# A change to a kernel

A Trainium2 kernel in raw Bass. Each change is traced through the code before it is run; then its result is given, and at the end why.

## The inputs

The reference program's inputs, by name, type and shape:

~~~text
x: float32 [128, 64, 128]
ctx_1024: float32 [128, 64, 128]
mask_1x1xSxS2_if1: int32 [1, 1, 64, 64]
mask_BxS2_if1: int32 [128, 64]
g_xattn: float32 [4]
g_ffn: float32 [4]
L0_xattn_Wq: float32 [128, 128]
L0_xattn_Wk: float32 [128, 128]
L0_xattn_Wv: float32 [128, 128]
L0_xattn_Wp: float32 [128, 128]
L0_xattn_bp: float32 [128]
L0_ffn_ln_gamma: float32 [128]
L0_ffn_ln_beta: float32 [128]
L0_ffn_router_w: float32 [8, 128]
L0_ffn_gate_up_w: float32 [8, 768, 128]
L0_ffn_down_w: float32 [8, 128, 384]
L0_ffn_shared_gate_up_w: float32 [256, 128]
L0_ffn_shared_down_w: float32 [128, 128]
L1_xattn_Wq: float32 [128, 128]
L1_xattn_bq: float32 [128]
L1_xattn_Wk: float32 [128, 128]
L1_xattn_bk: float32 [128]
L1_xattn_Wv: float32 [128, 128]
L1_xattn_bv: float32 [128]
L1_xattn_Wo: float32 [128, 128]
L1_xattn_bo: float32 [128]
L1_ffn_gate_w: float32 [8, 128]
L1_ffn_gate_b: float32 [8]
L1_ffn_rms_w: float32 [8]
L1_ffn_w1: float32 [8, 128, 256]
L1_ffn_b1: float32 [8, 256]
L1_ffn_w2: float32 [8, 256, 128]
L1_ffn_b2: float32 [8, 128]
L2_xattn_w_q: float32 [128, 128]
L2_xattn_w_k: float32 [128, 128]
L2_xattn_w_v: float32 [128, 128]
L2_xattn_w_o: float32 [128, 128]
L2_ffn_weight: float32 [128, 128]
L2_ffn_bias: float32 [128]
L3_xattn_Wq: float32 [16, 128, 8]
L3_xattn_bq: float32 [16, 8]
L3_xattn_Wk: float32 [16, 128, 8]
L3_xattn_bk: float32 [16, 8]
L3_xattn_Wv: float32 [16, 128, 8]
L3_xattn_bv: float32 [16, 8]
L3_xattn_Wo: float32 [128, 128]
L3_xattn_bo: float32 [128]
L3_ffn_router_w: float32 [8, 128]
L3_ffn_w1: float32 [8, 512, 128]
L3_ffn_b1: float32 [8, 512]
L3_ffn_w2: float32 [8, 128, 512]
L3_ffn_b2: float32 [8, 128]
~~~

## The kernel

This version passes the check below. Parts that the changes do not touch are left out, as marked.

~~~python
from contextlib import ExitStack
import numpy as np
import concourse.bass as bass
from concourse import mybir
F32 = mybir.dt.float32
F16 = mybir.dt.float16
BF16 = mybir.dt.bfloat16
F8 = mybir.dt.float8e4
I32 = mybir.dt.int32
ALU = mybir.AluOpType
ACT = mybir.ActivationFunctionType
AX = mybir.AxisListType.X
P = 128
BATCH, SEQ, D = 128, 64, 128
H, DH = 16, 8
TOK = BATCH * SEQ
TILES = TOK // P
LT = 4
CW = LT * P
CHUNKS = TILES // LT
NP = CHUNKS + 1
NK = CHUNKS + 2
NS = TILES + 2
NT = TILES + 1
PAIRS = H // 2
E = 8
EPS = 1e-5
NEG = 1e30
ATTN_SCALE = 1.0 / float(np.sqrt(np.float32(DH)))
GROUPS = {1: [2 * E]}
K0 = 4
N_CONST = 19
N_INIT = 17
# ... lines 34 to 39 stand in the diff
NG = TILES // GT
REGION = TOK + 256
SLOT = 256
NB = 2 * TOK // SLOT + E
XROWS = E * (REGION + SLOT)
YROWS = 2 * TOK + 2 * E * SLOT
# ... lines 46 to 50 left out
def program(nc, a, out):
    xg = nc.dram_tensor("xg", (XROWS, XW), F32, kind="Internal").ap()
    yg = nc.dram_tensor("yg", (YROWS, D), F32, kind="Internal").ap()
    with ExitStack() as ctx:
        def sb(name, shape, dt=F32):
            return ctx.enter_context(nc.sbuf_tensor(name, shape, dt))
# ... lines 57 to 59 left out
        def sem(name):
            sems[name] = ctx.enter_context(nc.semaphore(name))
            return sems[name]
        x_sb = sb("x_sb", [P, (TILES + LT) * D])
        work = sb("work", [P, 4096])
        sc = work[:, 0:2048].rearrange("p (b h k) -> p b h k", b=2, h=H)
        pT = work[:, 2048:4096].rearrange("p (b n) -> p b n", b=2)
# ... lines 67 to 80 left out
        xn = sb("xn", [P, LT, D])
        xT = sb("xT", [P, 2, CW])
        qT = sb("qT", [P, 2, CW])
        kT = sb("kT", [P, CW])
        kv_rot = sb("kv_rot", [P, CW])
        v32 = sb("v32", [P, CW])
        v2 = sb("v2", [P, 2, 2 * LT, 256])
        ones2 = sb("ones2", [P, 2, 32])
        gbo = sb("gbo", [P, D])
# ... lines 90 to 95 stand in the diff
        cosv = sb("cosv", [P, SEQ])
        sinv = sb("sinv", [P, SEQ])
        vec = sb("vec", [P, 24])
        rows = sb("rows", [1, 4, D])
        ones = sb("ones", [E, P])
        tg = sb("tg", [P, 8])
        st = sb("st", [P, LT, 6])
        mv = sb("mv", [P, LT, 2])
        ve = sb("ve", [P, LT])
        rstd = sb("rstd", [P, LT])
# ... lines 106 to 132 left out
        tokc = sb("tokc", [P, TILES])
# ... lines 134 to 160 left out
        psO = psum("psO", 512)
        psY = psum("psY", 512)
# ... lines 163 to 165 left out
        psG = [psO, psY]
        psB = [(psS, psO), (psT, psQ)]
        const_in, x_in, kexp_in = map(sem, ("const_in", "x_in", "kexp_in"))
        ctx_in = [sem("ctx_in0"), sem("ctx_in1")]
        watt_in, wffn_in, mask_in, out_done, x_rest = map(sem, ("watt_in", "wffn_in", "mask_in", "out_done", "x_rest"))
        init, setup, wq_ok, phase_done = map(sem, ("init", "setup", "wq_ok", "phase_done"))
        ln_mv, ln_eps, ln_rstd, ln_xn = map(sem, ("ln_mv", "ln_eps", "ln_rstd", "ln_xn"))
        xt_ps, xt_sb = map(sem, ("xt_ps", "xt_sb"))
        q_ps, q_ev, rope1, kt_ok, v_ok = map(sem, ("q_ps", "q_ev", "rope1", "kt_ok", "v_ok"))
# ... lines 175 to 180 stand in the diff
        FF = {}
        for n in (1,):
            FF[n] = {k: sem(f"{k}{n}") for k in ("up_ps", "act_ok", "dn_ps", "g_done", "r_ps", "r_seq", "r_act", "r_exp")}
# ... lines 184 to 199 stand in the diff
        CREDITED = [pt_ok, s_sub, t_ps, pv_ps, at_sb, y_ps, x_up, s_ps,
                    f_ps, f16_ok, fb_ok, q16_ok, x_f]
        for n in FF:
            CREDITED += [FF[n][k] for k in ("dn_ps", "g_done", "act_ok", "up_ps")]
        def val(i, u, per, plus):
            return per * u + plus if i is None else i * (2 * per) + (per * u + plus)
# ... lines 206 to 208 left out
        def xs(i, u, t, n=1):
            if i is None:
                return x_sb[:, (u * LT + t) * D:(u * LT + t + n) * D]
            return x_sb[:, bass.ds(i * (2 * CW) + (u * LT + t) * D, n * D)]
        def ctx_count(lay, i, u):
            n = 16 * (lay * (10 - u % 2) + u // 2 + 1)
            return n if i is None else i * 16 + n
        def v_ready(e, lay, i, u):
            if lay == 0:
                e.wait_ge(v_ok, val(i, u, 1, 1))
            else:
# ... lines 220 to 225 stand in the diff
            return ap.rearrange("p (a b) -> p a b", a=n)
        block = ctx.enter_context(nc.Block())
        @block.sync
        def _(sp):
            nconst = [0]
            def load(dst, src, s=const_in, **kw):
                sp.dma_start(dst, src, **kw).then_inc(s, 16)
                nconst[0] += s is const_in
            x_tiles = x_sb[:, 0:TILES * D].rearrange("p (t d) -> p t d", d=D)
            x_dram = a["x"].rearrange("(t p) d -> p t d", p=P)
            load(x_tiles[:, 0:LT, :], x_dram[:, 0:LT, :], x_in)
            for dst, name in ((ident, "ident"), (cosk, "cosk"), (sink, "sink"), (cosv, "cosv"), (sinv, "sinv"),
# ... lines 238 to 242 left out
            load(rbc[:, :, :], a["rbc"].broadcast_to([P, 4, E]))
            load(bias2[:, :], a["L2_bias"].broadcast_to([P, D]))
            load(wqs[:, 0, :], a["L2_w"])
            load(tri[:, :], a["tri"])
            load(tcon[:, :], a["tcon"].broadcast_to([P, 32 + NB + E * E]))
            load(tokc[:, :], a["tokc"])
            load(tg[:, :], a["gates"].broadcast_to([P, 8]))
# ... lines 250 to 253 left out
            def attention(lay):
# ... lines 255 to 257 left out
                def ctx_load(i, u):
                    if i is None:
# ... lines 260 to 266 left out
                def spread_k(i, u):
# ... lines 268 to 272 left out
                    for h in range(H):
                        sp.dma_start(kexp[DH * h:DH * h + DH, b, h % PAIRS, :], kT[DH * h:DH * h + DH, :]).then_inc(kexp_in, 16)
                def masks(i, u):
                    at = slice(u * LT, u * LT + LT) if i is None else bass.ds(sp.snap(i * (2 * LT) + u * LT), LT)
                    sp.wait_ge(m_ok, val(i, u, 1, 1))
                    for b in range(2):
                        src = a["mask_bk"][:, b, at, :]
                        sp.dma_start(m_int[:, b, :, :], src.broadcast_to([P, LT, SEQ])).then_inc(mask_in, 16)
                def y_load(i, u):
                    m = MO[0]
                    if i is None:
                        src = yg[u * 2 * CW:(u + 1) * 2 * CW, :]
                        if u >= 2:
                            sp.wait_ge(m["c_ok"], u - 1)
                    else:
                        src = yg[bass.ds(sp.snap(i * (4 * CW) + u * 2 * CW), 2 * CW), :]
                        sp.wait_ge(m["c_ok"], val(i, u, 1, -1))
# ... lines 290 to 320 left out
                sp.wait_ge(kexp_in, 16 * H * NK * (lay + 1))
# ... lines 322 to 325 left out
            def experts(lay):
                m = MO[lay]
                sp.wait_ge(m["tab"], 1)
                for x in range(E):
                    row = sp.value_load(padrow[0:1, x:x + 1], min_val=0, max_val=XROWS - SLOT)
                    sp.dma_start(xg[bass.ds(row, SLOT), :], a["pads"][x * SLOT:(x + 1) * SLOT, :]).then_inc(pad_done, 16)
                sp.wait_ge(pad_done, 16 * E * (1 + lay // 3))
                if lay == 0:
                    sp.wait_ge(m["sc_done"], 16 * 2 * TILES)
                else:
                    for k in range(4):
                        sp.wait_ge(m[f"sd{k}"], 16 * 2 * GT * (NG // 4))
                def rows_in(j):
                    b = j % WBUF
                    if j >= WBUF:
                        sp.wait_ge(m["t_ps"], j - WBUF + 1)
                        sp.wait_ge(m["row"], 4 * (j - WBUF + 1))
                    row = sp.value_load(table[0:1, j, 0:1], min_val=0, max_val=XROWS - SLOT)
                    sp.dma_start(xin[:, b, :, :], xg[bass.ds(row, SLOT), :].rearrange("(t p) d -> p t d", p=P))                        .then_inc(m[f"xl{b}"], 16)
                for j in range(NB):
                    rows_in(j)
            def results_in():
                m = MO[3]
                for u in range(CHUNKS):
                    if u >= 4:
                        sp.wait_ge(m["c_ok"], u - 3)
# ... lines 352 to 370 left out
        def _(pool):
            e = pool
            for s in CREDITED:
                e.sem_inc(s, K0)
# ... lines 375 to 470 left out
            def attention_routed(lay):
# ... lines 472 to 475 left out
                    e.tensor_scalar(mrstd[:, 0, b:b + LT], mmv[:, b:b + LT, 1], EPS, None, ALU.add).then_inc(m["ve"], 1)
# ... lines 477 to 479 left out
                def scatter(k):
                    g, c, t0 = k // 8, k // 4 % 2, 2 * (k % 4)
                    if k % 8 == 0:
                        e.wait_ge(m["seq"], MSTEPS[lay] * (g + 1))
                    for t in range(t0, t0 + 2):
                        e.indirect_dma_start(
                            out=xg, out_offset=bass.IndirectOffsetOnAxis(ap=posi[:, g, c, t:t + 1], axis=0),
                            in_=ring[g % 4][:, t, :], in_offset=None, bounds_check=XROWS - 1)\
                            .then_inc(m[f"sd{g % 4}"], 16)
                def behind_weighing(u, s):
                    k = 4 * (u - 6) + s - 3
                    if k >= 0:
                        e.wait_ge(pv_ps, K0 + lay * TILES + u * LT + s + 1)
# ... lines 493 to 513 left out
            def dispatch(lay):
# ... lines 515 to 517 left out
                def norm(g):
                    e.wait_ge(m["mv"], g + 1)
                    if g >= 2:
                        e.wait_ge(m["xn"], g - 1)
                    if lay == 0:
                        e.tensor_scalar(mrstd[:, g % 2, :], mmv[:, :, 1], 1.0 + EPS, EPS * EPS, ALU.mult, ALU.add)\
                            .then_inc(m["ve"], 1)
                    else:
                        e.tensor_scalar(mrstd[:, g % 2, :], mmv[:, :, 1], EPS, None, ALU.add).then_inc(m["ve"], 1)
                    e.wait_ge(m["ve"], g + 1)
                    e.tensor_tensor(mrstd[:, g % 2, :], mrstd[:, g % 2, :],
                                    mhalf[:, 0:1].broadcast_to([P, GT]), ALU.pow).then_inc(m["rstd"], 1)
                def scatter(g):
                    e.wait_ge(m["seq"], MSTEPS[lay] * (g + 1))
                    for c in range(2):
                        for t in range(GT):
                            e.indirect_dma_start(
                                out=xg, out_offset=bass.IndirectOffsetOnAxis(ap=posi[:, g, c, t:t + 1], axis=0),
                                in_=gio[:, g % 2, t, :], in_offset=None, bounds_check=XROWS - 1)\
                                .then_inc(m["sc_done"], 16)
# ... lines 538 to 586 left out
            for u in range(CHUNKS):
                y = yfin[u % 4]
                e.wait_ge(MO[3][f"yi{u % 4}"], 16 * (u // 4 + 1))
                e.tensor_tensor(y[:, :, 0, :], y[:, :, 0, :], y[:, :, 1, :], ALU.add).then_inc(MO[3]["y2"], 1)
        @block.scalar
        def _(act):
# ... lines 593 to 597 left out
            def xt(ph, i, u):
                n = val(i, u, 1, ph * NP + 1)
                e.wait_ge(xt_ps, n)
                if i is not None or u >= 2:
# ... lines 602 to 604 left out
                    else:
                        e.wait_ge(FF[1]["up_ps"], val(i, u - 1, sum(GROUPS[1]), K0))
                e.activation(xT[:, u % 2, :], psX[:, :], ACT.Copy).then_inc(xt_sb, 1)
# ... lines 608 to 612 left out
            def k_out(lay, i, u):
                n0 = lay * NK
                if i is not None or u + n0 > 0:
                    e.wait_ge(kexp_in, val(i, u, 16 * H, 16 * H * n0))
                if i is not None or u >= 2:
                    e.wait_ge(s_ps, val(i, u - 1, LT, K0 + lay * NS))
                kw = {} if lay in (0, 2) else {"bias": vec[:, (1 if lay == 1 else 4):(2 if lay == 1 else 5)]}
                q_use(lay, i, u, 0, kT[:, :], **kw)
                if lay == 0:
                    if i is not None or u > 0:
                        e.wait_ge(v_ok, val(i, u, 1, 0))
                    q_use(lay, i, u, 1, kv_rot[:, :])
            def v_out(lay, i, u):
                if lay == 0:
                    if i is not None or u > 0:
# ... lines 628 to 633 left out
                if i is not None or u >= 2:
                    e.wait_ge(pv_ps, val(i, u - 1, LT, K0 + lay * TILES))
                for par in range(2):
                    rows_ = slice(64 * par, 64 * par + 64)
                    ins = e.activation(v2[rows_, u % 2, :, :].rearrange("p t (x y) -> p (t x) y", y=32)[:, :, DH * par:DH * par + DH],
                                       v3(psQ[rows_, :], 64), ACT.Copy)
                ins.then_inc(q_ev, 1)
            def q_out(lay, i, u):
                if i is not None or u >= 2:
                    e.wait_ge(s_ps, val(i, u - 1, LT, K0 + lay * NS))
                kw = {} if lay in (0, 2) else {"bias": vec[:, (8 if lay == 1 else 9):(9 if lay == 1 else 10)]}
                q_use(lay, i, u, QUSES[lay] - 1, qT[:, u % 2, :], scale=ATTN_SCALE, **kw)
            def exps(lay, i, u, s):
                e.wait_ge(s_sub, val(i, u, LT, K0 + lay * NS + s + 1))
                e.activation(sc[:, s % 2], sc[:, s % 2], ACT.Exp).then_inc(p_ok, 1)
            def p_high(lay, i, u, s):
                e.wait_ge(t_ps, val(i, u, LT, K0 + lay * NT + s + 1))
# ... lines 651 to 661 stand in the diff
                if lay != 0:
                    e.activation(kv_rot[:, 0:P], ident[:, :], ACT.Identity, bias=vec[:, (2 if lay == 1 else 5):(3 if lay == 1 else 6)],
                                 scale=0.0).then_inc(bv_ok, 1)
                e.wait_ge(gb_ps, lay - lay // 3 + 1)
                e.activation(gbo[:, :], psX[:, 0:D], ACT.Copy, scale=tg[:, lay:lay + 1]).then_inc(gb_ok, 1)
            def attention(lay):
# ... lines 668 to 675 left out
                exps(lay, None, 0, 0)
                exps(lay, None, 0, 1)
                p_high(lay, None, 0, 0)
                def turn(i, u):
                    for s in range(LT):
                        if s == 1:
# ... lines 682 to 687 stand in the diff
                            v_out(lay, i, u + 1)
                        if s == 2:
                            k_out(lay, i, u + 2)
                    inverse(lay, i, u)
                turn(None, 0)
                turn(None, 1)
# ... lines 694 to 698 left out
            def attention_routed(lay):
                m = MO[lay]
                def turned(c):
                    e.wait_ge(m["xt_ps"], c + 1)
                    if c >= 1:
                        e.wait_ge(m["r_ps"], c)
                    e.activation(v32[:, :], psX[:, :], ACT.Copy).then_inc(m["xt_sb"], 1)
                def logits_out(c):
                    e.wait_ge(m["r_ps"], c + 1)
                    if c >= 2:
                        e.wait_ge(m["seq"], MSTEPS[lay] * (c // 2 - 1) + 2)
                    b = c % 2 * LT * E
                    e.activation(lgt[:, b:b + LT * E], psX[:, 0:LT * E], ACT.Copy).then_inc(m["lg"], 1)
                def expo(g):
                    e.wait_ge(m["seq"], MSTEPS[lay] * g + 2)
                    e.activation(mlg[:, 1, :], mlg[:, 0, :], ACT.Exp).then_inc(m["exp"], 1)
                def rank_out(g):
                    e.wait_ge(m["rank_ps"], g + 1)
                    if g >= 1:
                        e.wait_ge(m["seq"], MSTEPS[lay] * (g - 1) + 21)
                    e.activation(rnk[:, :], psX[:, GT * E:2 * GT * E], ACT.Copy).then_inc(m["rk"], 1)
# ... lines 720 to 755 left out
            def route_exp(i, u):
                f = FF[1]
                e.wait_ge(f["r_seq"], val(i, u, RSTEPS[1], REXP[1][0]))
                e.activation(rt[:, 4, :], rt[:, 3, :], ACT.Exp, scale=2.0 * float(np.sqrt(E))).then_inc(f["r_exp"], 1)
            def feed_forward(lay):
# ... lines 761 to 764 left out
                def block_act(i, u, hb):
                    n = u * nb + hb
                    e.wait_ge(f["up_ps"], val(i, u, nb, K0 + hb + 1))
                    e.wait_ge(f["dn_ps"], val(i, u, nb, K0 + hb - 3))
                    e.activation(hbuf[:, n % 4, :], psU[n % 4], ACT.Gelu, bias=b1[:, hb:hb + 1]).then_inc(f["act_ok"], 1)
                e.wait_ge(b2_ps, 1)
                e.activation(gbo[:, :], psY[:, 0:D], ACT.Copy).then_inc(b2_ok, 1)
# ... lines 772 to 781 left out
            def dispatch(lay):
                m = MO[lay]
                def turned(g, c):
                    n = 2 * g + c
                    e.wait_ge(m["xt_ps"], n + 1)
                    if lay == 0:
                        if n >= 2:
                            e.wait_ge(su_ps, n - 1)
                            e.wait_ge(m["r_ps"], g)
                        e.activation(xT[:, c, :], psX[:, :], ACT.Identity, bias=vec[:, 7:8], scale=vec[:, 6:7])\
                            .then_inc(m["xt_sb"], 1)
                    else:
                        if n >= 2:
                            e.wait_ge(m["r_ps"], g)
                        e.activation(xT[:, c, :], psX[:, :], ACT.Copy).then_inc(m["xt_sb"], 1)
# ... lines 797 to 801 left out
                def expo(g):
                    e.wait_ge(m["seq"], MSTEPS[lay] * g + 2)
                    e.activation(mlg[:, 1, :], mlg[:, 0, :], ACT.Exp).then_inc(m["exp"], 1)
                def expo2(g):
                    e.wait_ge(m["seq"], MSTEPS[lay] * g + 13)
                    e.activation(mcol[:, 6, :], mcol[:, 5, :], ACT.Exp).then_inc(m["exp"], 1)
# ... lines 808 to 816 left out
            def experts(lay):
                m, n = MO[lay], HB[lay]
                def turned(j):
# ... lines 820 to 825 left out
                    else:
                        e.activation(xgT[:, j % 2, :], psX[:, 0:SLOT], ACT.Copy).then_inc(m["t_sb"], 1)
                def weights_in(j):
                    b = j % WBUF
                    if j >= WBUF:
                        e.wait_ge(m["dn_ps"], j - WBUF + 1)
                        if lay == 3:
                            e.wait_ge(m["b_ok"], j - WBUF + 1)
                    row = e.value_load(table[0:1, j, 1:2], min_val=0, max_val=(E - 1) * P)
                    e.dma_start(wg[:, b, 0:WROW[lay]], a[f"wmoe{lay}"][bass.ds(row, P), :]).then_inc(m[f"wl{b}"], 16)
# ... lines 836 to 884 left out
            for u in range(CHUNKS):
                e.wait_ge(MO[3]["c_ok"], u + 1)
# ... lines 887 to 890 left out
        def _(pe):
# ... lines 892 to 894 left out
            def ln_t(ph, i, u):
                n = val(i, u, 1, ph * NP + 1)
                e.wait_ge(ln_xn, n)
                if ph in ATT and (i is not None or u >= 4):
                    e.wait_ge(x_up, val(i, u - 4, 1, K0 + ATT.index(ph) * CHUNKS + 1))
                if ph in ATT and i is None and u in (1, 2, 3):
                    e.wait_ge(xt_sb, ph * NP + u)
                if ph not in ATT and (i is not None or u > 0):
                    e.wait_ge(xt_sb, val(i, u, 1, ph * NP))
                for t in range(LT):
                    m = e.transpose(psX[:, t * P:(t + 1) * P], xn[:, t, :], ident[:, :])
                m.then_inc(xt_ps, 1)
# ... lines 907 to 923 left out
            def q_proj(lay, i, u):
                e.wait_ge(xt_sb, val(i, u, 1, ATT[lay] * NP + 1))
                q_free(lay, i, u, QUSES[lay] - 1)
                e.matmul(psQ[:, :], w_att[:, 0, :], xT[:, u % 2, :], start=True, stop=True).then_inc(q_ps, 1)
            def scores(lay, i, u, s):
                b = u % 2
                if s == 0:
                    e.wait_ge(kexp_in, val(i, u, 16 * H, 16 * H * (lay * NK + 1)))
                    e.wait_ge(q_ev, val(i, u, QUSES[lay], qbase(lay) + QUSES[lay]))
                e.wait_ge(s_sub, val(i, u, LT, K0 + lay * NS + s))
# ... lines 934 to 938 left out
                if masked:
                    for half in range(2):
                        for k in range(2):
                            rows_ = slice(64 * k, 64 * k + 64)
                            m = negm[rows_, 0, 0, 0:1, :] if lay == 1 else negm[rows_, b, half, s:s + 1, :]
                            e.matmul(psS[64 * half:64 * half + 64, 512 * k:512 * k + 512], ident16[rows_, rows_],
                                     m.broadcast_to([64, PAIRS, SEQ]), start=True, stop=False)
                for half in range(2):
                    for k in range(2):
                        c = s * P + half * SEQ
                        m = e.matmul(psS[64 * half:64 * half + 64, 512 * k:512 * k + 512], qT[64 * k:64 * k + 64, b, c:c + SEQ],
                                     kexp[64 * k:64 * k + 64, b, :, c:c + SEQ], start=not masked, stop=True)
                m.then_inc(s_ps, 1)
            def p_turn(lay, i, u, s):
                e.wait_ge(p_ok, val(i, u, LT, lay * NS + s + 1))
                e.wait_ge(pt_ok, val(i, u, LT, lay * NT + s + K0))
                for r in range(PAIRS):
                    m = e.transpose(psT[:, r * P:(r + 1) * P], sc[:, s % 2, 2 * r:2 * r + 2, :].rearrange("p a b -> p (a b)"), ident[:, :])
                m.then_inc(t_ps, 1)
            def weigh(lay, i, u, s):
                b = u % 2
                if s == 0:
                    v_ready(e, lay, i, u)
                    e.wait_ge(at_sb, val(i, u, 1, lay * CHUNKS + K0))
                e.wait_ge(pt_ok, val(i, u, LT, lay * NT + s + 1 + K0))
                for half in range(2):
# ... lines 965 to 979 stand in the diff
                if lay != 0:
                    e.wait_ge(bv_ok, lay - lay // 3)
                    e.matmul(psX[:, 0:D], kv_rot[:, 0:P], w_att[:, 3, :], start=True, stop=False)
                e.matmul(psX[:, 0:D], ones[0:1, :], rows[0:1, lay, :], start=(lay == 0), stop=True).then_inc(gb_ps, 1)
                e.wait_ge(gb_ok, lay - lay // 3 + 1)
            def out_proj(lay, i, u):
                e.wait_ge(at_sb, val(i, u, 1, lay * CHUNKS + 1 + K0))
                if i is not None or u + 3 <= CHUNKS:
                    e.wait_ge(xt_sb, val(i, u + 3, 1, ATT[lay] * NP + 1))
                elif u >= 1:
                    e.wait_ge(x_up, val(i, u, 1, lay * CHUNKS + K0))
                for t in range(LT):
                    m = e.matmul(psX[:, t * D:(t + 1) * D], aT[:, t * P:(t + 1) * P], w_att[:, 3, :], start=True, stop=True)
                m.then_inc(y_ps, 1)
            def attention(lay):
# ... lines 995 to 1005 left out
                def turn(i, u):
                    for s in range(LT):
                        scores(lay, i, *ahead(u, s, 2))
                        if s == 1:
                            q_proj(lay, i, u + 1)
                        if s == 3 and (i is not None or u + 2 <= CHUNKS):
# ... lines 1012 to 1017 stand in the diff
                            k_proj(lay, i, u + 2)
                        if s == 3 and (i is not None or u > 0):
                            out_proj(lay, i, u - 1)
                turn(None, 0)
                turn(None, 1)
# ... lines 1023 to 1028 left out
            def attention_routed(lay):
                m = MO[lay]
                def turn_x(c):
                    e.wait_ge(m["xn"], c + 1)
                    e.wait_ge(x_up, K0 + lay * CHUNKS + c + 2 if c + 2 <= CHUNKS else K0 + (lay + 1) * CHUNKS)
                    for t in range(LT):
                        mm = e.transpose(psX[:, t * P:(t + 1) * P], ring[c // 2 % 4][:, c % 2 * LT + t, 0:D], ident[:, :])
                    mm.then_inc(m["xt_ps"], 1)
                def route(c):
                    e.wait_ge(m["xt_sb"], c + 1)
                    for t in range(LT):
                        mm = e.matmul(psX[:, t * E:(t + 1) * E], v32[:, t * P:(t + 1) * P], rw[:, 2, :], start=True, stop=True)
                    mm.then_inc(m["r_ps"], 1)
                def rank(g):
                    e.wait_ge(m["seq"], MSTEPS[lay] * g + 18)
                    out8 = psX[:, GT * E:2 * GT * E].rearrange("p (t x) -> p t x", t=GT)
                    e.matmul(out8, tri16[:, :], mask16[:, :, :], start=True, stop=False)
                    for t in range(GT - 1):
                        e.matmul(out8[:, t + 1:, :], ones16[:, :], mask16[:, t:t + 1, :].broadcast_to([P, GT - 1 - t, E]),
                                 start=False, stop=False, skip_group_check=True)
                    e.matmul(out8, ones16[:, :], macc[:, lay // 3, g % 2, :].rearrange("p (a x) -> p a x", a=1)
                             .broadcast_to([P, GT, E]), start=False, stop=True).then_inc(m["rank_ps"], 1)
# ... lines 1051 to 1061 left out
                for u in range(CHUNKS + 4):
                    inside = u < CHUNKS
                    c = u - 3
                    for s in range(LT):
                        if inside:
                            scores(lay, None, *ahead(u, s, 2))
# ... lines 1068 to 1073 left out
                        if s == 3 and 0 <= c < CHUNKS:
                            e.wait_ge(m["lg"], c + 1)
# ... lines 1076 to 1079 left out
                        if s == 3 and u >= 5 and u % 2 == 1:
                            e.wait_ge(m["rk"], (u - 5) // 2 + 1)
# ... lines 1082 to 1091 left out
                e.wait_ge(m["seq"], MSTEPS[lay] * (NG - 1) + 20)
                e.matmul(psO[:, 0:E], ones16[:, :], macc[:, lay // 3, NG % 2, :], start=True, stop=True).then_inc(m["cnt_ps"], 1)
            def router(i, u):
                f = FF[1]
                e.wait_ge(xt_sb, val(i, u, 1, FFP[1] * NP + 1))
# ... lines 1097 to 1101 left out
                m.then_inc(f["r_ps"], 1)
            def dispatch(lay):
                m = MO[lay]
                def turn_x(g, c):
                    n = 2 * g + c
                    if c == 0:
                        e.wait_ge(m["xn"], g + 1)
                    if n >= 1:
                        e.wait_ge(m["xt_sb"], n)
                    for t in range(LT):
                        mm = e.transpose(psX[:, t * P:(t + 1) * P], gio[:, g % 2, c * LT + t, 0:D], ident[:, :])
                    mm.then_inc(m["xt_ps"], 1)
                def route(g, c):
                    e.wait_ge(m["xt_sb"], 2 * g + c + 1)
                    if c == 0 and g >= 1:
                        e.wait_ge(m["seq"], MSTEPS[lay] * (g - 1) + 2)
# ... lines 1118 to 1120 left out
                    if c == 1:
                        mm.then_inc(m["r_ps"], 1)
# ... lines 1123 to 1136 left out
                def rank(g):
                    e.wait_ge(m["seq"], MSTEPS[lay] * g + 18)
# ... lines 1139 to 1143 left out
                    e.matmul(out8, ones16[:, :], macc[:, lay // 3, g % 2, :].rearrange("p (a x) -> p a x", a=1)
                             .broadcast_to([P, GT, E]), start=False, stop=True).then_inc(m["rank_ps"], 1)
# ... lines 1146 to 1159 left out
                e.wait_ge(m["seq"], MSTEPS[lay] * NG)
                e.matmul(psO[:, 0:E], ones16[:, :], macc[:, lay // 3, NG % 2, :], start=True, stop=True).then_inc(m["cnt_ps"], 1)
            def experts(lay):
# ... lines 1163 to 1194 left out
                def down(j):
                    b, w = j % 2, wg[:, j % WBUF, :]
                    e.wait_ge(m["h_ok" if lay == 0 else "act_ok"], j + 1)
                    if j >= 1:
                        e.wait_ge(m["y_ok" if lay == 0 else "b_ok"], j)
# ... lines 1200 to 1214 left out
            def feed_forward(lay):
                ph = FFP[lay]
                if lay == 2:
                    e.wait_ge(wq_ok, 8)
                    def quant_out(i, u):
                        e.wait_ge(q16_ok, val(i, u, 1, 1 + K0))
                        e.wait_ge(f16_ok, val(i, u, 1, K0))
# ... lines 1222 to 1232 left out
                def up(i, u, hb):
                    n = u * nb + hb
                    if hb == 0:
                        e.wait_ge(xt_sb, val(i, u, 1, ph * NP + 1))
                    e.wait_ge(f["act_ok"], val(i, u, nb, K0 + hb - 3))
                    e.matmul(psU[n % 4], w_ffn[:, hb * P:(hb + 1) * P], xT[:, u % 2, :], start=True, stop=True)\
                        .then_inc(f["up_ps"], 1)
                def down(i, u, hb):
                    n = u * nb + hb
                    y = psG[u % 2]
                    if hb == 0:
                        e.wait_ge(f["g_done"], val(i, u, 1, K0 - 1))
                    e.wait_ge(f["act_ok"], val(i, u, nb, K0 + hb + 1))
# ... lines 1246 to 1251 left out
                e.matmul(psY[:, 0:D], ones[:, :], b2[:, :], start=True, stop=True).then_inc(b2_ps, 1)
# ... lines 1253 to 1287 left out
        def _(dve):
# ... lines 1289 to 1292 left out
            e.tensor_copy(ident16[:, :], ident[:, :])
            e.tensor_copy(tri16[:, :], tri[:, :])
            e.tensor_scalar(negm[:, 0, 0, 0, :], m_int[:, 0, 0, :], 0.0, -NEG, ALU.is_equal, ALU.mult).then_inc(m_ok, 1)
            w, big, half, full = (wqs[:, k, :] for k in range(4))
# ... lines 1297 to 1299 left out
            e.tensor_scalar(half, w, 16.0, -16.0, ALU.min, ALU.max)
            e.tensor_tensor(big, w, w, ALU.mult).then_inc(wq_ok, 1)
            e.wait_ge(wq_ok, 2)
            e.tensor_scalar(wq8[:, 1, :], half, 1.0, None, ALU.mult, saturate=False)
# ... lines 1304 to 1306 left out
            e.tensor_copy(half, wq8[:, 1, :]).then_inc(wq_ok, 1)
            e.wait_ge(wq_ok, 5)
            e.tensor_tensor(full, full, half, ALU.subtract).then_inc(wq_ok, 1)
# ... lines 1310 to 1312 left out
            e.tensor_tensor(wq16[:, :], full, half, ALU.add).then_inc(wq_ok, 1)
# ... lines 1314 to 1316 left out
            def ln_stats(i, u):
# ... lines 1318 to 1320 left out
                for t in range(LT):
                    m = e.bn_aggr(mv[:, t, :], st[:, t, :])
                m.then_inc(ln_mv, 1)
            def ln_apply(ph, i, u):
# ... lines 1325 to 1327 left out
                if i is not None or ph * NP + u > 0:
                    e.wait_ge(xt_ps, val(i, u, 1, ph * NP))
                for t in range(LT):
                    m = e.tensor_scalar(xn[:, t, :], xs(i, u, t), mv[:, t, 0:1], rstd[:, t:t + 1], ALU.subtract, ALU.mult)
                m.then_inc(ln_xn, 1)
            def over_keys(col):
                return col.rearrange("p (a b) -> p a b", b=1).broadcast_to([P, H, SEQ])
            def shift(lay, i, u, s):
                n = val(i, u, LT, lay * NS + s + 1)
                e.wait_ge(s_ps, val(i, u, LT, K0 + lay * NS + s + 1))
                e.wait_ge(t_ps, val(i, u, LT, K0 + lay * NT + s - 1))
                src = v3(psS[:, :], H)
# ... lines 1340 to 1348 stand in the diff
                if lay != 2:
                    e.wait_ge(x_b, val(i, u, 1, (lay - lay // 3) * CHUNKS + 1))
                e.scalar_tensor_tensor(xs(i, u, 0, LT), psX[:, :], tg[:, lay:lay + 1], xs(i, u, 0, LT),
                                       ALU.mult, ALU.add).then_inc(x_up, 1)
            def masks(i, u):
                e.wait_ge(mask_in, val(i, u, 32, 32))
                e.tensor_scalar(negm[:, u % 2], m_int[:, :, :, :], 0.0, -NEG, ALU.is_equal, ALU.mult).then_inc(m_ok, 1)
            def combine(i, u):
                m = MO[0]
                e.wait_ge(m["y2"], val(i, u, 1, 1))
                e.tensor_tensor(v3(xs(i, u, 0, LT), LT), v3(xs(i, u, 0, LT), LT), yin[u % 2][:, :, 0, :], ALU.add)\
                    .then_inc(m["c_ok"], 1)
            def combine_out(u):
                m = MO[3]
                e.wait_ge(m["y2"], u + 1)
                e.tensor_tensor(v3(xs(None, u, 0, LT), LT), v3(xs(None, u, 0, LT), LT), yfin[u % 4][:, :, 0, :], ALU.add)\
                    .then_inc(m["c_ok"], 1)
            def attention(lay):
                if lay == 2:
                    masks(None, 0)
                if lay == 1:
                    combine(None, 0)
                    combine(None, 1)
                    e.wait_ge(MO[0]["c_ok"], 2)
                ln(ATT[lay], None, 0)
                if lay == 0:
                    e.wait_ge(x_rest, 16)
# ... lines 1376 to 1381 stand in the diff
                        if lay == 1 and s == 1 and u + 2 < CHUNKS:
                            e.wait_ge(MO[0]["c_ok"], val(i, u, 1, 3))
                        shift(lay, i, *ahead(u, s, 2))
                        if s == 0:
                            if lay == 1 and u + 2 < CHUNKS:
                                combine(i, u + 2)
                            if i is not None or u >= 2:
                                x_update(lay, i, u - 2)
                            if lay == 2:
                                masks(i, u + 1)
                        if s == 1 and more:
# ... lines 1393 to 1398 stand in the diff
                with e.Fori(0, (CHUNKS - 4) // 2) as i:
                    turn(i, 2)
                    turn(i, 3)
                turn(None, CHUNKS - 2)
                turn(None, CHUNKS - 1)
                x_update(lay, None, CHUNKS - 2)
                x_update(lay, None, CHUNKS - 1)
            def attention_routed(lay):
                m = MO[lay]
                def per8(k):
                    return mlg[:, k, :].rearrange("p (t x) -> p t x", t=GT)
                def over8(c):
                    return c.rearrange("p (a b) -> p a b", b=1).broadcast_to([P, GT, E])
                def col(k):
                    return over8(mcol[:, k, :])
                def row(k):
                    return rbc[:, k:k + 1, :].broadcast_to([P, GT, E])
                def steps(g, first):
                    k = [MSTEPS[lay] * g + first]
                    def step(fn, *args):
                        e.wait_ge(m["seq"], k[0])
                        fn(*args).then_inc(m["seq"], 1)
                        k[0] += 1
                    return step
                def stats(c):
                    b = c % 2 * LT
                    if c >= 2:
                        e.wait_ge(m["xn"], c - 1)
# ... lines 1427 to 1431 left out
                    mm.then_inc(m["mv"], 1)
                def apply(c):
                    b = c % 2 * LT
                    if c >= 8 and c % 2 == 0:
                        e.wait_ge(m[f"sd{c // 2 % 4}"], 16 * 2 * GT * (c // 8))
                    e.wait_ge(m["rstd"], c + 1)
                    e.wait_ge(m["mv"], c + 1)
# ... lines 1439 to 1441 left out
                    mm.then_inc(m["xn"], 1)
                def shifted(g):
                    step = steps(g, 0)
                    logit = lgt[:, :].rearrange("p (t x) -> p t x", t=GT)
                    e.wait_ge(m["lg"], 2 * g + 2)
                    step(e.tensor_reduce, mcol[:, 0, :], logit, AX, ALU.max)
                    step(e.tensor_tensor, per8(0), logit, col(0), ALU.subtract)
                def probabilities(g):
                    step = steps(g, 2)
                    e.wait_ge(m["exp"], g + 1)
                    step(e.tensor_reduce, mcol[:, 1, :], per8(1), AX, ALU.add)
# ... lines 1453 to 1464 left out
                def second_choice(g):
# ... lines 1466 to 1472 left out
                    if g >= 1:
                        e.wait_ge(m["rank_ps"], g)
# ... lines 1475 to 1479 left out
                def places(g):
                    step = steps(g, 20)
                    e.wait_ge(m["rk"], g + 1)
# ... lines 1483 to 1548 left out
            def dispatch(lay):
# ... lines 1550 to 1554 left out
                def row(k):
                    return rbc[:, k:k + 1, :].broadcast_to([P, GT, E])
                def stats(g):
# ... lines 1558 to 1562 left out
                    mm.then_inc(m["mv"], 1)
                def apply(g):
                    e.wait_ge(m["rstd"], g + 1)
                    e.wait_ge(m["mv"], g + 1)
                    if g >= 2:
                        e.wait_ge(m["sc_done"], 16 * 2 * GT * (g - 1))
# ... lines 1569 to 1606 left out
                    e.tensor_tensor(mask16[:, :, :], msel[:, g, 0, :, :], msel[:, g, 1, :, :], ALU.add).then_inc(m["seq"], 1)
                    k[0] += 1
                    e.wait_ge(m["seq"], k[0])
                    e.tensor_reduce(mcol[:, 8, :], mask16[:, :, :].rearrange("p t x -> p x t"), AX, ALU.add).then_inc(m["seq"], 1)
                    k[0] += 1
                    e.wait_ge(m["seq"], k[0])
                    e.tensor_tensor(macc[:, lay // 3, (g + 1) % 2, :], macc[:, lay // 3, g % 2, :], mcol[:, 8, :], ALU.add).then_inc(m["seq"], 1)
# ... lines 1614 to 1724 left out
                    e.tensor_tensor(flag, xin[:, b, :, D], eb[:, 1, j:j + 1].broadcast_to([P, 2]), ALU.is_equal).then_inc(m["row"], 1)
                    e.wait_ge(m["row"], 4 * j + 1)
                    e.tensor_tensor(yidx[:, b, :], xin[:, b, :, D + 1], flag, ALU.subtract).then_inc(m["row"], 1)
                    e.tensor_tensor(part, xin[:, b, :, D + 2], flag, ALU.mult).then_inc(m["row"], 1)
                    e.wait_ge(m["row"], 4 * j + 3)
                    e.tensor_tensor(ygate[:, b, :], xin[:, b, :, D + 3], part, ALU.add).then_inc(m["row"], 1)
# ... lines 1731 to 1875 left out
        return np.stack(ms, axis=1)
# ... lines 1877 to 1939 left out
~~~

## The check

Each version is built for the chip and then run in the instruction-level simulator with its race detector on. The run must end, and the outputs must be finite and agree with the reference within bounds. A version can fail by a data race, a semaphore race, a deadlock, NaN or inf, wrong values, a read of memory that it has not written, or a refusal by the build. The simulator fills memory that was never written with NaN and refuses most reads of bytes that still belong to an earlier tile.

## Change 1, to the kernel above

~~~diff
--- before.py
+++ after.py
@@ -34,6 +34,7 @@
 RSTEPS = {1: 13}
 REXP = {1: (7,)}
 QUSES = [5, 3, 3, 3]
+SUMS = (1,2)
 ATT = [0, 1, 3, 5]
 FFP = {1: 2, 2: 4}
 GT = 8
@@ -90,6 +91,8 @@
         aT = sb("aT", [P, CW])
         rden = sb("rden", [P, CW])
         mx = sb("mx", [P, H])
+        den = sb("den", [P, LT, H])
+        rec = sb("rec", [P, LT, H, DH])
         ident = sb("ident", [P, P])
         cosk = sb("cosk", [P, SEQ])
         sink = sb("sink", [P, SEQ])
@@ -175,6 +178,7 @@
         s_ps, s_max, s_sub, p_ok, t_ps, pt_ok, pv_ps, rd_ok, at_sb = map(
             sem, ("s_ps", "s_max", "s_sub", "p_ok", "t_ps", "pt_ok", "pv_ps", "rd_ok", "at_sb"))
         s_go, ln_d = map(sem, ("s_go", "ln_d"))
+        den_ok, rec_ok, rec_t = map(sem, ("den_ok", "rec_ok", "rec_t"))
         bv_ok, gb_ps, gb_ok, x_b, y_ps, x_up = map(sem, ("bv_ok", "gb_ps", "gb_ok", "x_b", "y_ps", "x_up"))
         m_ok, b2_ps, b2_ok = map(sem, ("m_ok", "b2_ps", "b2_ok"))
         x_g = sem("x_g")
@@ -184,16 +188,17 @@
         MO = {}
         for n in (0, 3):
             MO[n] = {k: sem(f"m_{k}{n}") for k in (
-                "mv", "ve", "rstd", "xn", "xt_ps", "xt_sb", "r_ps", "seq", "exp", "rank_ps", "sc_done",
+                "mv", "ve", "rstd", "xn", "xt_ps", "xt_sb", "r_ps", "seq", "exp", "rank_ps",
                 "cnt_ps", "tab", "t_ps", "t_sb", "up_ps", "act_ok", "h_ok", "dn_ps", "y_ok",
-                "row", "y2", "b_ok", "c_ok", "lg", "rk", "nrm")}
+                "row", "y2", "c_ok") + (("sc_done",) if n == 0 else ("lg", "rk", "b_ok"))}
             for k in range(WBUF):
                 MO[n][f"xl{k}"] = sem(f"m_xl{k}_{n}")
                 MO[n][f"wl{k}"] = sem(f"m_wl{k}_{n}")
                 MO[n][f"ys{k}"] = sem(f"m_ys{k}_{n}")
-            for k in range(4):
-                MO[n][f"sd{k}"] = sem(f"m_sd{k}_{n}")
+            for k in range(2 if n == 0 else 4):
                 MO[n][f"yi{k}"] = sem(f"m_yi{k}_{n}")
+        for k in range(4):
+            MO[3][f"sd{k}"] = sem(f"m_sd{k}_3")
         su_ps, su_act, su_h, sd_ps, su_x = map(sem, ("su_ps", "su_act", "su_h", "sd_ps", "su_x"))
         zero_done, pad_done = map(sem, ("zero_done", "pad_done"))
         q8_ok, q16_ok, f_ps, f16_ok, fb_ok, x_f = map(sem, ("q8_ok", "q16_ok", "f_ps", "f16_ok", "fb_ok", "x_f"))
@@ -220,6 +225,8 @@
                 e.wait_ge(q_ev, val(i, u, QUSES[lay], qbase(lay) + 2))
         def qbase(lay):
             return NP * sum(QUSES[:lay]) + (lay + 1 if lay else 0)
+        def sum_base(lay):
+            return CHUNKS * sum(n in SUMS for n in range(lay))
         def ahead(u, s, by):
             return u + (s + by) // LT, (s + by) % LT
         def v3(ap, n):
@@ -651,11 +658,25 @@
                 e.wait_ge(pv_ps, val(i, u, LT, K0 + lay * TILES + s - 1))
                 e.activation(pT[:, s % 2, :], psT[:, :], ACT.Copy).then_inc(pt_ok, 1)
             def inverse(lay, i, u):
+                if lay in SUMS:
+                    e.wait_ge(rec_t, val(i, u, 1, sum_base(lay) + 1))
+                    e.wait_ge(at_sb, val(i, u, 1, K0 + lay * CHUNKS))
+                    e.activation(rden[:, :], psY[:, :], ACT.Copy).then_inc(rd_ok, 1)
+                    return
                 e.wait_ge(pv_ps, val(i, u, LT, K0 + lay * TILES + LT))
                 e.wait_ge(at_sb, val(i, u, 1, K0 + lay * CHUNKS))
                 e.activation(rden[:, :], psY[:, :], ACT.Ln).then_inc(ln_d, 1)
                 e.wait_ge(ln_d, val(i, u, 1, lay * CHUNKS + 1))
                 e.activation(rden[:, :], rden[:, :], ACT.Exp, scale=-1.0).then_inc(rd_ok, 1)
+            def reciprocals(lay, i, u):
+                e.wait_ge(den_ok, val(i, u, LT, LT * (sum_base(lay) + 1)))
+                e.activation(den[:, :, :], den[:, :, :], ACT.Ln).then_inc(ln_d, 1)
+                e.wait_ge(ln_d, val(i, u, 1, lay * CHUNKS + 1))
+                if i is not None or u > 0 or sum_base(lay) > 0:
+                    e.wait_ge(rec_t, val(i, u, 1, sum_base(lay)))
+                e.activation(rec[:, :, :, :].rearrange("p t h d -> p (t h) d"),
+                             den[:, :, :].rearrange("p t (h b) -> p (t h) b", b=1).broadcast_to([P, LT * H, DH]),
+                             ACT.Exp, scale=-1.0).then_inc(rec_ok, 1)
             def bias_out(lay):
                 if lay == 2:
                     return
@@ -682,6 +703,8 @@
                             q_out(lay, i, u + 1)
                         if s == 3 and (i is not None or u + 2 <= CHUNKS):
                             xt(ATT[lay], i, u + 2)
+                        if s == 3 and lay in SUMS:
+                            reciprocals(lay, i, u)
                         p_high(lay, i, *ahead(u, s, 1))
                         exps(lay, i, *ahead(u, s, 2))
                         if s == 0:
@@ -965,15 +988,21 @@
                     for hi in range(2):
                         for c in range(4):
                             at = (c + 4 * hi) * P + 64 * half
-                            e.matmul(psO[32 * c:32 * c + 32, s * P + 64 * half:s * P + 64 * half + 64],
-                                     v2[:, b, 2 * s + half, 64 * c + 16 * hi:64 * c + 16 * hi + 32],
-                                     pT[:, s % 2, at:at + 64], start=(hi == 0), stop=(hi == 1))
-                for hi in range(2):
+                            m = e.matmul(psO[32 * c:32 * c + 32, s * P + 64 * half:s * P + 64 * half + 64],
+                                         v2[:, b, 2 * s + half, 64 * c + 16 * hi:64 * c + 16 * hi + 32],
+                                         pT[:, s % 2, at:at + 64], start=(hi == 0), stop=(hi == 1))
+                for hi in range(0 if lay in SUMS else 2):
                     for c in range(4):
                         at = (c + 4 * hi) * P
                         m = e.matmul(psY[32 * c:32 * c + 32, s * P:(s + 1) * P], ones2[:, hi, :], pT[:, s % 2, at:at + P],
                                      start=(hi == 0), stop=(hi == 1))
                 m.then_inc(pv_ps, 1)
+            def turn_rec(lay, i, u):
+                e.wait_ge(rec_ok, val(i, u, 1, sum_base(lay) + 1))
+                e.wait_ge(at_sb, val(i, u, 1, lay * CHUNKS + K0))
+                for t in range(LT):
+                    m = e.matmul(psY[:, t * P:(t + 1) * P], rec[:, t, :, :].rearrange("p h d -> p (h d)"), ident[:, :], start=True, stop=True)
+                m.then_inc(rec_t, 1)
             def bias_row(lay):
                 if lay == 2:
                     return
@@ -1012,6 +1041,8 @@
                             ln_t(ATT[lay], i, u + 2)
                         p_turn(lay, i, *ahead(u, s, 1))
                         weigh(lay, i, u, s)
+                        if s == 3 and lay in SUMS:
+                            turn_rec(lay, i, u)
                         if s == 0:
                             v_proj(lay, i, u + 1)
                         if s == 2:
@@ -1340,9 +1371,17 @@
                 e.tensor_reduce(mx[:, :], src, AX, ALU.max).then_inc(s_max, 1)
                 e.wait_ge(s_max, n)
                 e.tensor_tensor(sc[:, s % 2], src, over_keys(mx[:, :]), ALU.subtract).then_inc(s_sub, 1)
+            def sums(lay, i, u, s):
+                e.wait_ge(p_ok, val(i, u, LT, lay * NS + s + 1))
+                if s == 0 and (i is not None or u > 0 or sum_base(lay) > 0):
+                    e.wait_ge(rec_ok, val(i, u, 1, sum_base(lay)))
+                e.tensor_reduce(den[:, s, :].rearrange("p (c h j) -> p h c j", c=4, h=2),
+                                sc[:, s % 2].rearrange("p (h c j) k -> p h c j k", h=2, c=4), AX, ALU.add).then_inc(den_ok, 1)
             def normalise(lay, i, u):
+                e.wait_ge(y_ps, val(i, u, 1, K0 + lay * CHUNKS))
+                if lay in SUMS:
+                    e.wait_ge(pv_ps, val(i, u, LT, K0 + lay * TILES + LT))
                 e.wait_ge(rd_ok, val(i, u, 1, lay * CHUNKS + 1))
-                e.wait_ge(y_ps, val(i, u, 1, K0 + lay * CHUNKS))
                 e.tensor_tensor(aT[:, :], psO[:, :], rden[:, :], ALU.mult).then_inc(at_sb, 1)
             def x_update(lay, i, u):
                 e.wait_ge(y_ps, val(i, u, 1, K0 + lay * CHUNKS + 1))
@@ -1376,6 +1415,8 @@
                 ln(ATT[lay], None, 1)
                 for s in range(2):
                     shift(lay, None, 0, s)
+                if lay in SUMS:
+                    sums(lay, None, 0, 0)
                 def turn(i, u):
                     more = i is not None or u + 2 <= CHUNKS
                     for s in range(LT):
@@ -1393,6 +1434,8 @@
                             ln_stats(i, u + 2)
                         if s == 2 and more:
                             ln_apply(ATT[lay], i, u + 2)
+                        if lay in SUMS and (i is not None or s < 3 or u + 1 < CHUNKS):
+                            sums(lay, i, *ahead(u, s, 1))
                     normalise(lay, i, u)
                 turn(None, 0)
                 turn(None, 1)
~~~

### Trace

1. The hunks, in order.
 - `SUMS = (1,2)`: layers 1 and 2 take a new path.
 - New SBUF: `den` [P,4,16], `rec` [P,4,16,8], F32.
 - New semaphores: `den_ok`, `rec_ok`, `rec_t`.
 - `MO` is trimmed: `nrm` goes for both layers; layer 0 loses `lg`, `rk`, `b_ok`, `sd*`, `yi2`, `yi3`; layer 3 loses `sc_done`.
 - `sum_base` is a counting helper.
 - Scalar: `inverse` copies `psY` to `rden` for SUMS; `reciprocals` (Ln, Exp) is called at s == 3.
 - Tensor: `weigh` drops its `psY` matmuls for SUMS; `turn_rec` writes `psY` after weigh at s == 3.
 - Vector: `sums` is added, `normalise` waits are reordered with a `pv_ps` wait added, and the calls are placed.

2. Constants: TILES = 64, LT = 4, CHUNKS = 16, NS = 66, NT = 65. `sum_base` gives 0 for layer 1 and 16 for layer 2. `val` with i gives 2*per*i + per*u + plus, and i runs 0 to 5 with u = 2, 3, so chunks 2 to 13 are covered.

3. Trimmed semaphores. Is a dropped name still used? `sc_done` appears in `experts` under `if lay == 0` and in `dispatch`. The `sd` names appear in the other branch of `experts` and in `attention_routed`. `b_ok` is used under `lay == 3` or as the alternative to `y_ok`. `lg` and `rk` appear in `attention_routed`. Layer 0 uses `yin[u % 2]`, two slots, while layer 3 uses `yi{u % 4}`. The calls of `dispatch` and any use of `nrm` are in lines left out. The printed lines agree with the split. More semaphores leave than the three that arrive.

4. SBUF growth: den 256 bytes and rec 2048 bytes per partition, 2304 in all. The total cannot be formed from the printed lines.

5. Number of `sums` calls. One before the turns (tile 0), then `ahead(u, s, 1)` in each slot. Turn 0 handles tiles 1 to 4, a middle turn 7 handles 29 to 32, turn 15 handles 61, 62, 63, and s == 3 is skipped by `u + 1 < CHUNKS`. That is 64 per layer. `reciprocals` waits for `den_ok` at 4*(u + sum_base + 1): chunk 0 of layer 1 needs 4, chunk 15 needs 64, chunk 0 of layer 2 needs 68. Increments match.

6. Could `sums` read `sc` before the exponentials or after an overwrite? It waits `p_ok` for lay*66 + tile + 1, incremented by the ACTIVATE of that tile; 66 exps run per layer, so the base fits. The next writer of the half is `shift(tile + 2)`. In slot n the Vector queue does `shift(n+2)` and then `sums(n+1)`; `sums(n)` stood in slot n-1, so the read is earlier on a queue the Trainium skill calls strict FIFO. FIFO issue alone is not completion. The overwrite of `sc` is the subtract, which waits on `s_max` from a reduce that itself follows `sums(n)`. The skill's VectorE page also describes a next op not starting until the pipe empties, with its warning only for read-after-write; this is a write after a read. The scalar engine's in-place Exp on the half comes after `s_sub` of that shift.

7. `den` reuse. Tile 0 of chunk u+1 waits `rec_ok` at u+1+sum_base, the completion of the Exp that read chunk u. For layer 2 chunk 0 the condition `sum_base(lay) > 0` makes the wait 16. Tiles 1 to 3 follow on the same queue behind that wait. Ln writes `den` after `den_ok`; Exp reads it after `ln_d` at lay*16+u+1. In a SUMS layer `ln_d` comes only from `reciprocals`, once per chunk, so layer 3 still starts from 48.

8. `rec` reuse. Exp for chunk u waits `rec_t` at u+sum_base, which is `turn_rec(u-1)` complete. The first chunk of layer 1 has no earlier reader, and layer 2 waits 16. `turn_rec(u)` waits `rec_ok` at u+1+sum_base. Closed both ways.

9. `psY` and `rden`. `turn_rec` waits `at_sb` at K0 + lay*16 + u, so `normalise(u-1)` is done, and that followed `rd_ok` from the copy reading `psY`. `inverse` waits `rec_t` at u+1+sum_base before reading the bank, and `at_sb` before writing `rden`. Does entry to a layer have a new conflict? The first `psY` write now comes later than the removed one, behind all waits `weigh` makes, so nothing before it is less ordered. On leaving, `out_proj(15)` waits `at_sb` for chunk 15, which covers the last copy.

10. `psO`. The old path reached `pv_ps` through `inverse`; now `normalise` waits `pv_ps` at K0 + lay*64 + 4u + 4 itself. The last `psO` matmul carries the increment because `m =` was added in that loop, and matmuls complete in program order by the skill. The next chunk's `weigh` at s == 0 waits `at_sb`. Closed.

11. Deadlock, turn u. Vector slot 2: `sums(4u+3)` needs exps from Scalar slot 1. Scalar slot 3: `xt(u+2)` needs `ln_t` at Tensor slot 3, fed by `ln_apply` at Vector slot 2, which precedes `sums` there. Then `reciprocals` needs `den_ok` from Vector slot 2 and `rec_t` of the previous turn. Vector slot 3: `shift` of tile 4u+5 needs scores issued first in Tensor slot 3; `sums(4u+4)` needs exps of Scalar slot 2 and `rec_ok(u)`. Tensor slot 3: `p_turn(4u+4)` needs `p_ok` of Scalar slot 2; `weigh(4u+3)` needs `p_high` of slot 2; `turn_rec` needs `rec_ok`. `out_proj(u-1)` needs `xt_sb` for chunk u+2, issued before `reciprocals`. `inverse(u)` then needs `rec_t`, and `normalise(u)` needs `y_ps` of `out_proj(u-1)`, which depends on nothing in `normalise(u)`. No cycle. Turn 0 lacks `out_proj`, and its `y_ps` wait is K0 + lay*16, already met. In turn 15 the last sum is in slot 2, before Scalar needs it.

12. Do the values land on the right heads? The `psO` row is 32c + 16hi + 8a + d, from columns 64c + 16hi and the `DH * par` placement, and it meets pair c + 4hi, head 8hi + 2c + a. `sums` maps source head 8h + 2c + j to den index 4c + 2h + j. Flattened with d this is 32c + 16h + 8j + d, the same row. `turn_rec` multiplies the transpose of rec[:, t] by the identity, giving [row, query] at column t*128 + 64*half + q, which matches `psO`. The sum of exps equals the old ones product; masked keys give 0, and the row maximum gives at least 1, so Ln is finite.

13. Legality. The reduce input has free dims 2,4,2,64, four of them, within the 4-D tensor layout the Trainium skill describes under SBUF operands; the output has three with steps 2,4,1. All F32 in SBUF. Exp reads a broadcast step of 0 over [64,8]. `turn_rec` has K = M = 128, N = 128, F32 into one bank; start=True clears bits only, and earlier column blocks keep their data since nothing accumulates onto them.

14. Weighing: no fault stands. The riskiest new access is the rewriting of `den` for the next chunk while Scalar may still use it, closed by `e.wait_ge(rec_ok, val(i, u, 1, sum_base(lay)))`. What remains is the unseen use of trimmed names, the space total, and the builder's view of the five-dimensional reduce. The forecast is a pass.

Verdict before the run: it passes the check (chance of passing: 85 in 100).

### Result

The version passed the check. It also gave the right result on a Trainium2 chip.

## Why change 1 passed

A near version failed with a data race:

~~~text
RaceCondition: Single-core race (core 0)
WRITE(den) without proper synchronization with prior op READ(den) which is Activation instruction #561, but this WRITE is only synchronized with Activation instructions through #560.
Prior Instruction I-7818 : ACT Activation wait:S[ln_d]>=17 out=[dt.float32@rec_set:[[512, 128], [1, 512]]] in=[dt.float32@den_set:[[64, 128], [1, 64], [0, 8]], 0, -1, 0] func=ActivationFunctionType.Exp  update:S[rec_ok]++1
Current Instruction I-25459 : DVE TensorReduce wait:S[ln_d]>=17 out=[dt.float32@den_set:[[64, 128], [2, 2], [4, 4], [1, 2]]] in=[dt.float32@work_set:[[4096, 128], [64, 16], [1, 64]]] op=AluOpType.add axis=AxisListType.X  update:S[den_ok]++1
~~~

From that version to this one:

~~~diff
--- before.py
+++ after.py
@@ -1374,6 +1374,6 @@
             def sums(lay, i, u, s):
                 e.wait_ge(p_ok, val(i, u, LT, lay * NS + s + 1))
-                if s == 0 and (i is not None or u > 0 or lay > 0):
-                    e.wait_ge(ln_d, val(i, u, 1, lay * CHUNKS))
+                if s == 0 and (i is not None or u > 0 or sum_base(lay) > 0):
+                    e.wait_ge(rec_ok, val(i, u, 1, sum_base(lay)))
                 e.tensor_reduce(den[:, s, :].rearrange("p (c h j) -> p h c j", c=4, h=2),
                                 sc[:, s % 2].rearrange("p (h c j) k -> p h c j k", h=2, c=4), AX, ALU.add).then_inc(den_ok, 1)
~~~

The easiest place to break is the reuse of `den`. In each chunk Scalar reads it twice, first in the in-place `ACT.Ln`, then in the `ACT.Exp` that writes `rec`. Vector refills it with the next chunk's sums.

The refill is held by `e.wait_ge(rec_ok, val(i, u, 1, sum_base(lay)))`. `rec_ok` is incremented by the Exp, the last reader. Tiles 1 to 3 follow on the same queue.

The near version waited on `ln_d`, which only shows that the Ln is done. In layer 1, chunk 1, that wait is 16 + 1 = 17, and chunk 0's Ln meets it. The Exp I-7818 waits for the same `ln_d` >= 17 before it starts, so the reduce I-25459 may write `den` while the Exp reads it. The message says this: the write is synchronized through Activation instruction #560, while the reader is #561. The passing line needs `rec_ok` >= 1 there, and the guard changes to `sum_base(lay) > 0` because layer 1's first chunk has no earlier `rec_ok`.

The deciding rule, that a buffer may be refilled only after its last reader's completion, comes from the message and the code. The Trainium skill's overview adds that engines run in parallel and meet only through semaphores. The passing version ran correctly on the chip; the near version there is not run.

The trace in hindsight. The forecast was right. Step 7 decided it: it names `rec_ok` as "the completion of the Exp that read chunk u", the very reader in the near version's message, and step 14 ranks that access as the riskiest.



Step 3 rested on left-out lines for the `dispatch` calls and `nrm`, and step 4 could form no space total. The pass settles both, along with step 14's doubt about the builder's view of the reduce: the message shows its input lowered to [64, 16], [1, 64] beside the partition dimension, and its output to [2, 2], [4, 4], [1, 2], the steps step 13 gave.

To carry over. When a new buffer is read by two chained instructions on one engine and refilled by another engine, check that what the refill waits on shows the last reader's completion, and is not just the semaphore that releases that reader.
